# A change to a kernel

A Trainium2 kernel in raw Bass. Each change is traced through the code before it is run; then its result is given, and at the end why.

## The inputs

From the reference program:

~~~python
kernel_name = 'mk_gnn_preln_d4_gnn_r32_793d81'
~~~

The reference program's inputs, by name, type and shape:

~~~text
x: float32 [50000, 128]
src: int32 [25000]
dst: int32 [25000]
edge_attr_4: float32 [25000, 4]
edge_weight: float32 [25000]
L0_gnn_W_self: float32 [2, 128, 128]
L0_gnn_b_self: float32 [2, 128]
L0_gnn_W_neigh: float32 [2, 128, 128]
L0_gnn_b_neigh: float32 [2, 128]
L0_gnn_layer_bias: float32 [2, 128]
L0_gnn_W_agg: float32 [128, 128]
L0_gnn_b_agg: float32 [128]
L1_gnn_W: float32 [128, 128]
L1_gnn_b: float32 [128]
L2_gnn_W_msg1: float32 [260, 128]
L2_gnn_b_msg1: float32 [128]
L2_gnn_W_msg2: float32 [128, 128]
L2_gnn_b_msg2: float32 [128]
L2_gnn_W_z: float32 [256, 128]
L2_gnn_b_z: float32 [128]
L2_gnn_W_r: float32 [256, 128]
L2_gnn_b_r: float32 [128]
L2_gnn_W_h: float32 [256, 128]
L2_gnn_b_h: float32 [128]
L3_gnn_W: float32 [128, 128]
L3_gnn_a: float32 [256]
~~~

## The kernel

This version passes the check below. Parts that the changes do not touch are left out, as marked.

~~~python
from contextlib import ExitStack
import concourse.bass as bass
from concourse import mybir
ALU = mybir.AluOpType
ACT = mybir.ActivationFunctionType
F32 = mybir.dt.float32
I32 = mybir.dt.int32
AX_X = mybir.AxisListType.X
RMAX = bass.bass_isa.ReduceOp.max
RADD = bass.bass_isa.ReduceOp.add
P = 128
D = 128
T = 4
R = 4
GW = P * T
N = 50000
E = 25000
EG = -(-E // GW)
NG = -(-N // GW)
PAD_ROW = N + GW
ZR = -(-(PAD_ROW + 1) // (P * EG))
ROWS = ZR * P * EG
# ... lines 23 to 27 left out
SRC, DST, DST_KEY, SRC_KEY = 0, T, 2 * T, 3 * T
def over_groups(eng, n, *parts, last=0, ring=R):
    R = ring
    latest = max(delay for _, delay in parts)
    ahead = max(0, -min(delay for _, delay in parts))
    first, end = -(-(R + latest) // R) * R, (n - ahead - last) // R * R
# ... lines 34 to 47 left out
def wait_apart(eng, sem, value, passed):
    eng.wait_ge(sem, value)
    eng.sem_inc(passed, 1)
def await_overlapped(eng, stored, g, per_store=16):
    if isinstance(g, int) and g == NG - 1:
        before = g - 1
        eng.wait_ge(stored[before % len(stored)], per_store * (before // len(stored) + 1))
class Chain:
    def __init__(self, eng, sem, per_group, passed):
        self.passed = passed
        self.eng, self.sem, self.per_group, self.n = eng, sem, per_group, per_group
    def start(self, g):
        assert self.n == self.per_group
        self.base, self.n = g * self.per_group, 0
    def done(self, instruction, apart=False):
        instruction.then_inc(self.sem, 1)
        self.n += 1
        if apart:
            wait_apart(self.eng, self.sem, self.base + self.n, self.passed)
        else:
            self.eng.wait_ge(self.sem, self.base + self.n)
def tiled(ap):
    return ap.rearrange("p (j d) -> p j d", j=T)
def rows_of(table, g, w=D):
    first = N - GW if isinstance(g, int) and g == NG - 1 else g * GW
    return table[bass.ds(first, GW), 0:w].rearrange("(p j) d -> p (j d)", j=T)
class Shared:
    def __init__(self, nc, ctx):
        self.nc, self.ctx = nc, ctx
        self.ident = self.keep("ident", [P, P])
        self.before = self.keep("before", [P, GW])
        self.spare = self.keep("spare", [P, T])
# ... lines 80 to 85 stand in the diff
        self.scale = self.keep("scale", [P, NG * T])
        self.eps = self.keep("eps", [P, 1])
        self.junk = self.keep("junk", [P, T, GW])
    def keep(self, name, shape, dt=F32):
        return self.ctx.enter_context(self.nc.sbuf_tensor(name, shape, dt))
    def sem(self, name):
        return self.ctx.enter_context(self.nc.semaphore(name))
class Phase:
# ... lines 94 to 96 left out
    def sb(self, name, shape, dt=F32):
        return self.ctx.enter_context(self.nc.sbuf_tensor(self.tag + name, shape, dt))
    def ps(self, name, shape):
        return self.ctx.enter_context(self.nc.psum_tensor(self.tag + name, shape, F32))
    def sem(self, name):
        self.sems.append(self.nc.alloc_semaphore(name=self.tag + name))
        return self.sems[-1]
    def end(self):
# ... lines 105 to 107 left out
def load_constants(nc, sh, ident, before, spare, counting):
    loaded, cleared = sh.sem("constants_loaded"), sh.sem("zeros_set")
    with nc.Block() as block:
        @block.sync
        def _(sp):
            sp.dma_start(sh.ident[:, :], ident).then_inc(loaded, 16)
            sp.dma_start(sh.before[:, :], before).then_inc(loaded, 16)
            sp.dma_start(sh.spare[:, :], spare).then_inc(loaded, 16)
            sp.dma_start(sh.lanes[:, :], counting[:, 0:P].to_broadcast([P, P])).then_inc(loaded, 16)
# ... lines 117 to 123 left out
NORM_STEPS = 2
def normalise(nc, chain, x, stats, mv, rstd, measured, root_ready, g):
    n = x.shape[1]
    for j in range(n):
        last = nc.vector.bn_stats(stats[:, j, :], x[:, j, :])
    chain.done(last, apart=True)
    for j in range(n):
        last = nc.vector.bn_aggr(mv[:, j, :], stats[:, j, :])
    last.then_inc(measured, 1)
    chain.eng.wait_ge(root_ready, g + 1)
    chain.done(nc.vector.reciprocal(rstd[:, 0:n], rstd[:, 0:n]))
    for j in range(n):
        last = nc.vector.tensor_scalar(x[:, j, :], x[:, j, :], mv[:, j, 0:1], rstd[:, j:j + 1],
                                       ALU.subtract, ALU.mult)
    return last
# ... lines 139 to 167 left out
class Lookup:
    def __init__(self, ph, sh, table, nodes):
        self.sh, self.table, self.nodes = sh, table, nodes
# ... lines 171 to 174 left out
        self.result = ph.sb("result", [P, EG * T])
        self.psE, self.psL = ph.ps("psE", [P, GW]), ph.ps("psL", [P, T, GW])
        self.keys_in, self.placed = ph.sem("all_keys_in"), ph.sem("placed")
        self.marked, self.turned, self.markT_ready = ph.sem("marked"), ph.sem("marks_turned"), ph.sem("markT_ready")
        self.looked, self.found, self.noted = ph.sem("looked"), ph.sem("found"), ph.sem("noted")
    def load(self, sp):
        sp.dma_start(self.keys[:, :], self.nodes).then_inc(self.keys_in, 16)
    def place(self, nc, dve):
# ... lines 183 to 198 left out
    def vector_parts(self, nc, dve):
# ... lines 200 to 215 left out
        def note(g, s, k, back):
            dve.wait_ge(self.found, g + 1)
            nc.vector.tensor_copy(self.result[:, bass.ds(g * T, T)], self.value[:, s, :]).then_inc(self.noted, 1)
# ... lines 219 to 236 left out
    def scalar_parts(self, nc, act):
        def turned_marks(g, s, k, back):
            act.wait_ge(self.turned, g + 1)
            if back == R:
                act.wait_ge(self.looked, g - R + 1)
            nc.scalar.activation(self.markT[:, s, :], self.psE[:, :], ACT.Copy).then_inc(self.markT_ready, 1)
        return ((turned_marks, 1),)
def linear_edges(nc, sh, tag, table, acc, w, weight, ends, dst_rows, scale=None, norm=False, bias=None,
                 clear_first=False, clear_next=None,
                 find_share=None, share=False):
    with ExitStack() as ctx:
        ph = Phase(sh, tag, ctx)
        W, B = ph.sb("weight", [P, D]), ph.sb("bias", [P, D])
        end, key = ph.sb("ends", [P, R, T], I32), ph.sb("keys", [P, R, T], I32)
# ... lines 251 to 253 left out
        hT = ph.sb("hT", [P, GW])
        msg = ph.sb("msg", [P, R, T, w])
        eq = ph.sb("eq", [P, R, block_at(T, T)])
        keyf, count, way = ph.sb("keyf", [P, R, T]), ph.sb("count", [P, T]), ph.sb("way", [P, R, T])
        stats, mv, rstd = ph.sb("stats", [P, T, 6]), ph.sb("mv", [P, T, 2]), ph.sb("rstd", [P, T])
# ... lines 259 to 261 left out
        psT, psM, psS = ph.ps("psT", [P, GW]), ph.ps("psM", [P, GW]), ph.ps("psS", [P, halves, GW])
        if find_share is not None:
            find = Lookup(ph, sh, sh.degree, find_share)
        weights_in = ph.sem("weights_in")
        ends_in = [ph.sem(f"ends_in{s}") for s in range(R)]
        loaded = [ph.sem(f"keys_in{s}") for s in range(R)]
        gathered = [ph.sem(f"rows_gathered{s}") for s in range(R)]
        cleared, next_cleared = ph.sem("acc_cleared"), ph.sem("next_cleared")
        ones_set, own, united, normed = ph.sem("ones_set"), ph.sem("norm_steps"), ph.sem("unite_steps"), ph.sem("rows_normed")
        measured, root_ready = ph.sem("rows_measured"), ph.sem("root_ready")
        turned, hT_ready, product = ph.sem("rows_turned"), ph.sem("hT_ready"), ph.sem("product")
# ... lines 273 to 330 left out
        def _(dve):
# ... lines 332 to 337 left out
            def norm_rows(g, s, k, back):
                norms.start(g)
                dve.wait_ge(gathered[s], (k + 1) * 64)
                normalise(nc, norms, x[:, s], stats, mv, rstd, measured, root_ready, g).then_inc(normed, 1)
# ... lines 342 to 347 left out
            def messages(g, s, k, back):
# ... lines 349 to 352 left out
                if scale is not None:
                    by = factor[:, s, :].unsqueeze(2).to_broadcast([P, T, D])
                    last = nc.vector.tensor_tensor(msg[:, s, :, 0:D], tiled(psM[:, :]), by, ALU.mult)
                else:
                    by = B[:, :].unsqueeze(1).to_broadcast([P, T, D])
                    last = nc.vector.tensor_tensor(msg[:, s, :, 0:D], tiled(psM[:, :]), by, ALU.add)
# ... lines 359 to 430 left out
        self.sh, self.table = sh, table
        self.x, self.stats = ph.sb("all_x", [P, R, 2 * T, D]), ph.sb("all_stats", [P, R, 2 * T, 6])
        self.mv, self.root = ph.sb("all_mv", [P, R, 2 * T, 2]), ph.sb("all_root", [P, R, 2 * T])
        self.loaded = [ph.sem(f"all_rows_in{s}") for s in range(R)]
        self.counted, self.measured, self.rooted, self.kept = (ph.sem(n) for n in (
            "all_counted", "all_measured", "all_rooted", "all_kept"))
    def load(self, sp, g, s, back):
        if back == R:
            sp.wait_ge(self.counted, g - R + 1)
        for half in range(2):
            rows = self.x[:, s, half * T:(half + 1) * T, :].rearrange("p j d -> p (j d)")
            sp.dma_start(rows, rows_of(self.table, g * 2 + half)).then_inc(self.loaded[s], 16)
    def vector_parts(self, nc, dve, passed):
        def count(g, s, k, back):
            dve.wait_ge(self.loaded[s], (k + 1) * 32)
            if back == R:
                dve.wait_ge(self.measured, g - R + 1)
            for j in range(2 * T):
                i = nc.vector.bn_stats(self.stats[:, s, j, :], self.x[:, s, j, :])
            i.then_inc(self.counted, 1)
        def measure(g, s, k, back):
            wait_apart(dve, self.counted, g + 1, passed)
            for j in range(2 * T):
                i = nc.vector.bn_aggr(self.mv[:, s, j, :], self.stats[:, s, j, :])
            i.then_inc(self.measured, 1)
        def keep(g, s, k, back):
            at = bass.ds(g * (2 * T), 2 * T)
            dve.wait_ge(self.measured, g + 1)
            dve.wait_ge(self.rooted, g + 1)
            nc.vector.tensor_copy(self.sh.mean[:, at], self.mv[:, s, :, 0]).then_inc(self.kept, 1)
            nc.vector.reciprocal(self.sh.scale[:, at], self.root[:, s, :]).then_inc(self.kept, 1)
        return count, measure, keep
    def take_root(self, nc, act):
        def take_root(g, s, k, back):
            act.wait_ge(self.measured, g + 1)
            if back == R:
                act.wait_ge(self.kept, 2 * (g - R + 1))
            nc.scalar.activation(self.root[:, s, :], self.mv[:, s, :, 1], ACT.Sqrt, bias=self.sh.eps[:, :]
                                 ).then_inc(self.rooted, 1)
        return take_root
def mlp_edges(nc, sh, tag, table, acc, w1, b1, w2, b2, ends, dst_rows, attrT):
    with ExitStack() as ctx:
        ph = Phase(sh, tag, ctx)
        W1s, W1d, W2, B2 = (ph.sb(n, [P, D]) for n in ("w1_src", "w1_dst", "w2", "b2"))
        W1e, B1 = ph.sb("w1_attr", [T, D]), ph.sb("b1", [P, 1])
        end, key = ph.sb("ends", [P, R, 2 * T], I32), ph.sb("keys", [P, R, T], I32)
# ... lines 477 to 479 left out
        hT, hidden = ph.sb("hT", [P, 2 * GW]), ph.sb("hidden", [P, GW])
        msg = ph.sb("msg", [P, R, T, D])
        eq = ph.sb("eq", [P, R, block_at(T, T)])
        keyf, count, way = ph.sb("keyf", [P, R, T]), ph.sb("count", [P, T]), ph.sb("way", [P, R, T])
        stats, mv, rstd = ph.sb("stats", [P, 2 * T, 6]), ph.sb("mv", [P, 2 * T, 2]), ph.sb("rstd", [P, 2 * T])
        to = ph.sb("to", [P, R, T], I32)
        sums = ph.sb("sums", [P, R, T, D])
        psT, psH, psM, psS = ph.ps("psT", [P, 2 * GW]), ph.ps("psH", [P, GW]), ph.ps("psM", [P, GW]), ph.ps("psS", [P, GW])
        weights_in = ph.sem("weights_in")
        ends_in = [ph.sem(f"ends_in{s}") for s in range(R)]
        loaded = [ph.sem(f"keys_in{s}") for s in range(R)]
        gathered = [ph.sem(f"rows_gathered{s}") for s in range(R)]
        own, united, normed = ph.sem("norm_steps"), ph.sem("unite_steps"), ph.sem("rows_normed")
        measured, root_ready = ph.sem("rows_measured"), ph.sem("root_ready")
        turned, hT_ready, preact = ph.sem("rows_turned"), ph.sem("hT_ready"), ph.sem("preactivation")
        hidden_ready, product, msg_ready = ph.sem("hidden_ready"), ph.sem("product"), ph.sem("msg_ready")
# ... lines 496 to 503 left out
            def load(g, s, k, back):
                if back == R:
                    sp.wait_ge(gathered[s], k * 128)
                sp.dma_start(end[:, s, :], ends[g, :, SRC:SRC + 2 * T]).then_inc(ends_in[s], 16)
                if back == R:
                    sp.wait_ge(msg_ready, 2 * (g - R + 1))
                sp.dma_start(key[:, s, :], ends[g, :, DST_KEY:DST_KEY + T]).then_inc(loaded[s], 16)
                sp.dma_start(row[:, s, :], dst_rows[bass.ds(g, 1), :].to_broadcast([P, GW])).then_inc(loaded[s], 16)
                sp.dma_start(attr[:, s, :], attrT[:, bass.ds(g * GW, GW)]).then_inc(loaded[s], 16)
                every.load(sp, g, s, back)
# ... lines 514 to 545 left out
            def norm_rows(g, s, k, back):
                norms.start(g)
                dve.wait_ge(gathered[s], (k + 1) * 128)
                normalise(nc, norms, x[:, s], stats, mv, rstd, measured, root_ready, g).then_inc(normed, 1)
# ... lines 550 to 619 left out
def gcn_nodes(nc, sh, tag, table, acc, w, weights, biases, out, norm=False, last_layer=None, copy=None):
    R, products = (4, 2) if last_layer else (8, 2)
    with ExitStack() as ctx:
        ph = Phase(sh, tag, ctx)
        n_bias = biases.shape[0]
        W, bias_rows, bias = ph.sb("weights", [P, 2 * D]), ph.sb("bias_rows", [P, n_bias, D]), ph.sb("bias", [P, D])
        x, sums = ph.sb("x", [P, R, T * D]), ph.sb("sums", [P, R, T, w])
        hT = ph.sb("hT", [P, R, GW])
# ... lines 628 to 630 left out
        stats, mv = ph.sb("stats", [P, T, 6]), ph.sb("mv", [P, R, T, 2])
        rstd, minus = ph.sb("rstd", [P, R, T]), ph.sb("minus_mean", [P, R, T])
        psT, psP = ph.ps("psT", [P, GW]), ph.ps("psP", [P, products, T, 2 * D])
# ... lines 634 to 641 left out
        weights_in, spare_cleared = ph.sem("weights_in"), ph.sem("spare_cleared")
# ... lines 643 to 645 left out
        counted, measured, root_ready = ph.sem("counted"), ph.sem("rows_measured"), ph.sem("root_ready")
        inverted, factors_ready, normed = ph.sem("inverted"), ph.sem("factors_ready"), ph.sem("rows_normed")
        neighbours, scaled = ph.sem("neighbours_added"), ph.sem("scaled")
        turned, hT_ready, product = ph.sem("rows_turned"), ph.sem("hT_ready"), ph.sem("product")
        combined, biased, leaked = ph.sem("combined"), ph.sem("biased"), ph.sem("leaked")
        turned2, h2T_ready, product2 = ph.sem("turned2"), ph.sem("h2T_ready"), ph.sem("product2")
        added, finished = ph.sem("added"), ph.sem("finished")
# ... lines 653 to 667 left out
            def load(g, s, k, back):
                if back == R:
                    sp.wait_ge(turned, g - R + 1)
                    sp.wait_ge(neighbours, g - R + 1)
                    if norm:
                        sp.wait_ge(degree_set, g - R + 1)
                sp.dma_start(x[:, s, :], rows_of(table, g)).then_inc(loaded[s], 16)
                sp.dma_start(sums[:, s, :, :].rearrange("p j d -> p (j d)"), rows_of(acc, g, w)).then_inc(loaded[s], 16)
# ... lines 676 to 683 left out
        def _(dve):
            passed = ph.sem("dve_waits_passed")
# ... lines 686 to 690 left out
            def count(g, s, k, back):
                dve.wait_ge(loaded[s], (k + 1) * 32)
                if back:
                    dve.wait_ge(measured, g)
                for j in range(T):
                    i = nc.vector.bn_stats(stats[:, j, :], x[:, s, j * D:(j + 1) * D])
                i.then_inc(counted, 1)
            def measure(g, s, k, back):
                wait_apart(dve, counted, g + 1, passed)
                for j in range(T):
                    i = nc.vector.bn_aggr(mv[:, s, j, :], stats[:, j, :])
                i.then_inc(measured, 1)
            def invert(g, s, k, back):
                dve.wait_ge(root_ready, g + 1)
                nc.vector.reciprocal(rstd[:, s, :], rstd[:, s, :]).then_inc(inverted, 1)
            def centre(g, s, k, back):
                dve.wait_ge(inverted, g + 1)
                nc.vector.scalar_tensor_tensor(minus[:, s, :], mv[:, s, :, 0], -1.0, rstd[:, s, :], ALU.mult, ALU.mult
                                               ).then_inc(factors_ready, 1)
# ... lines 710 to 757 left out
            else:
                over_groups(dve, NG, (totals, 0), (add_neighbours, 1), (shares, 0), (combine, 1), (leak, 2), (add_rest, 4),
                            ring=R)
        @block.gpsimd
        def _(pool):
            passed = ph.sem("pool_waits_passed")
# ... lines 764 to 782 left out
        def _(pe):
            pe.wait_ge(weights_in, n_weights)
            def turn(g, s, k, back):
# ... lines 786 to 794 left out
            def multiply(g, s, k, back):
# ... lines 796 to 819 left out
        def _(act):
            def take_root(g, s, k, back):
                act.wait_ge(measured, g + 1)
                nc.scalar.activation(rstd[:, s, :], mv[:, s, :, 1], ACT.Sqrt, bias=sh.eps[:, :]).then_inc(root_ready, 1)
            def normalise(g, s, k, back):
                act.wait_ge(factors_ready, g + 1)
                for j in range(T):
                    c = slice(j * D, (j + 1) * D)
                    i = nc.scalar.activation(x[:, s, c], x[:, s, c], ACT.Relu, scale=rstd[:, s, j:j + 1],
                                             bias=minus[:, s, j:j + 1])
                i.then_inc(normed, 1)
            def transposed(g, s, k, back):
                act.wait_ge(turned, g + 1)
                if back == R:
                    act.wait_ge(product, g - R + 1)
                nc.scalar.activation(hT[:, s, :], psT[:, :], ACT.Copy).then_inc(hT_ready, 1)
            def split_leaky(g, s, k, back):
                act.wait_ge(biased, g + 1)
                nc.scalar.activation(part[:, s, :], h[:, s, :], ACT.Relu, scale=1 - SLOPE)
                nc.scalar.activation(h[:, s, :], h[:, s, :], ACT.Copy, scale=SLOPE).then_inc(scaled, 1)
            def transposed2(g, s, k, back):
# ... lines 841 to 843 left out
                nc.scalar.activation(h2T[:, s, :], psT2[:, :], ACT.Copy).then_inc(h2T_ready, 1)
            def store(g, s, k, back):
                await_overlapped(act, stored, g, per_store)
                if last_layer:
                    act.wait_ge(finished, g + 1)
                    act.dma_start(rows_of(out, g), new[:, s, :]).then_inc(stored[s], 16)
                    act.dma_start(rows_of(copy, g), new[:, s, :]).then_inc(stored[s], 16)
                else:
                    act.wait_ge(leaked, g + 1)
                    act.dma_start(rows_of(out, g), h[:, s, :]).then_inc(stored[s], 16)
            if last_layer:
                over_groups(act, NG, (transposed, 0), (transposed2, 3), (store, 5), ring=R)
            else:
# ... lines 857 to 863 stand in the diff
        W = {n: ph.sb("w" + n, [P, 2, D]) for n in "zrh"}
        B = {n: ph.sb("b" + n, [P, 1]) for n in "zrh"}
# ... lines 866 to 871 stand in the diff
        normed = ph.sem("rows_normed")
        turned, acc_turned, hT_ready, aT_ready = (ph.sem(n) for n in ("turned", "acc_turned", "hT_ready", "aT_ready"))
        z_in, r_in, z_ready, r_ready = (ph.sem(n) for n in ("z_in", "r_in", "z_ready", "r_ready"))
        reset, cand, cand_ready = (ph.sem(n) for n in ("reset", "candidate", "candidate_ready"))
        mixing, back_turned, added = ph.sem("mixing"), ph.sem("back_turned"), ph.sem("added")
        block = ctx.enter_context(nc.Block())
        @block.sync
        def _(sp):
# ... lines 880 to 885 stand in the diff
            def load(g, s, k, back):
                if back == R:
                    sp.wait_ge(added, g - R + 1)
                    sp.wait_ge(acc_turned, g - R + 1)
                sp.dma_start(x[:, s, :], rows_of(table, g)).then_inc(loaded[s], 16)
                sp.dma_start(sums[:, s, :], rows_of(acc, g)).then_inc(loaded[s], 16)
            over_groups(sp, NG, (load, 0), ring=R)
            sp.wait_ge(spare_cleared, 32)
# ... lines 894 to 899 stand in the diff
                    dve.wait_ge(turned, g - R + 1)
                for j in range(T):
                    c, at = slice(j * D, (j + 1) * D), bass.ds(g * T + j, 1)
                    i = nc.vector.tensor_scalar(xn[:, s, c], x[:, s, c], sh.mean[:, at], sh.scale[:, at],
                                                ALU.subtract, ALU.mult)
                i.then_inc(normed, 1)
            def reset_h(g, s, k, back):
                dve.wait_ge(r_ready, g + 1)
                nc.vector.tensor_tensor(r[:, s, :], r[:, s, :], hT[:, s, :], ALU.mult).then_inc(reset, 1)
            def add(g, s, k, back):
# ... lines 910 to 917 stand in the diff
            def mix(g, s, k, back):
                pool.wait_ge(cand_ready, g + 1)
                pool.wait_ge(z_ready, g + 1)
                nc.gpsimd.tensor_tensor(t[:, s, :], t[:, s, :], hT[:, s, :], ALU.subtract).then_inc(mixing, 1)
                pool.wait_ge(mixing, g * 3 + 1)
                nc.gpsimd.tensor_tensor(t[:, s, :], t[:, s, :], z[:, s, :], ALU.mult).then_inc(mixing, 1)
                pool.wait_ge(mixing, g * 3 + 2)
                nc.gpsimd.tensor_tensor(t[:, s, :], t[:, s, :], hT[:, s, :], ALU.add).then_inc(mixing, 1)
# ... lines 926 to 932 stand in the diff
                    pe.wait_ge(aT_ready, g)
                for j in range(T):
                    i = pe.transpose(psA[:, j * P:(j + 1) * P], sums[:, s, j * D:(j + 1) * D], sh.ident[:, :])
                i.then_inc(acc_turned, 1)
                pe.wait_ge(normed, g + 1)
                if back:
                    pe.wait_ge(hT_ready, g)
                for j in range(T):
                    i = pe.transpose(psH[:, j * P:(j + 1) * P], xn[:, s, j * D:(j + 1) * D], sh.ident[:, :])
                i.then_inc(turned, 1)
            def gates(g, s, k, back):
                pe.wait_ge(hT_ready, g + 1)
                pe.wait_ge(aT_ready, g + 1)
                for n, ps, read, done in (("r", psR, r_ready, r_in), ("z", psZ, z_ready, z_in)):
# ... lines 947 to 949 left out
                    pe.matmul(ps[:, :], W[n][:, 1, :], aT[:, s, :], start=False, stop=True).then_inc(done, 1)
            def candidate(g, s, k, back):
# ... lines 952 to 955 left out
                pe.matmul(psC[:, :], W["h"][:, 0, :], r[:, s, :], start=False, stop=True).then_inc(cand, 1)
            def turn_back(g, s, k, back):
                pe.wait_ge(mixing, (g + 1) * 3)
                if back:
                    pe.wait_ge(added, g)
                for j in range(T):
                    i = pe.transpose(psO[:, j * D:(j + 1) * D], t[:, s, j * P:(j + 1) * P], sh.ident[:, :])
                i.then_inc(back_turned, 1)
# ... lines 964 to 970 stand in the diff
                    act.wait_ge(cand, g - R + 1)
                    act.wait_ge(mixing, (g - R + 1) * 3)
                nc.scalar.activation(aT[:, s, :], psA[:, :], ACT.Copy).then_inc(aT_ready, 1)
                act.wait_ge(turned, g + 1)
                nc.scalar.activation(hT[:, s, :], psH[:, :], ACT.Relu).then_inc(hT_ready, 1)
            def squash(g, s, k, back):
# ... lines 977 to 980 left out
                nc.scalar.activation(r[:, s, :], psR[:, :], ACT.Sigmoid, bias=B["r"][:, :]).then_inc(r_ready, 1)
                act.wait_ge(z_in, g + 1)
                nc.scalar.activation(z[:, s, :], psZ[:, :], ACT.Sigmoid, bias=B["z"][:, :]).then_inc(z_ready, 1)
            def bend(g, s, k, back):
                act.wait_ge(cand, g + 1)
# ... lines 986 to 999 stand in the diff
        logit = keep.sb("logit", [P, EG * T])
# ... lines 1001 to 1031 stand in the diff
                passed = ph.sem("pool_waits_passed")
# ... lines 1033 to 1041 stand in the diff
            @block.vector
# ... lines 1043 to 1107 stand in the diff
            top, all_top, minus, total, all_total, inverse = (ph.sb(n, [P, 1]) for n in (
                "top", "all_top", "minus_top", "total", "all_total", "inverse"))
            pad_in, steps = ph.sem("outside_in"), ph.sem("steps")
            block = inner.enter_context(nc.Block())
            @block.sync
            def _(sp):
                sp.dma_start(pad[:, :], outside).then_inc(pad_in, 16)
            @block.vector
            def _(dve):
                passed = ph.sem("dve_waits_passed")
                dve.wait_ge(pad_in, 16)
                nc.vector.tensor_tensor(logit[:, :], logit[:, :], pad[:, :], ALU.add).then_inc(steps, 1)
                dve.wait_ge(steps, 1)
                nc.vector.reduce_max(top[:, :], logit[:, :], AX_X).then_inc(steps, 1)
                dve.wait_ge(steps, 5)
                nc.vector.reciprocal(inverse[:, :], all_total[:, :]).then_inc(steps, 1)
                dve.wait_ge(steps, 6)
                nc.vector.tensor_scalar(weight[:, :], weight[:, :], inverse[:, 0:1], None, ALU.mult).then_inc(steps, 1)
                dve.wait_ge(steps, 7)
            @block.gpsimd
            def _(pool):
                passed = ph.sem("pool_waits_passed")
# ... lines 1130 to 1141 left out
        with ExitStack() as inner:
# ... lines 1143 to 1146 left out
            keyf, count, way = ph.sb("keyf", [P, R, T]), ph.sb("count", [P, T]), ph.sb("way", [P, R, T])
# ... lines 1148 to 1154 left out
            def _(sp):
                def load(g, s, k, back):
                    if back == R:
                        sp.wait_ge(msg_ready, 2 * (g - R + 1))
                    sp.dma_start(key[:, s, :], ends[g, :, SRC_KEY:SRC_KEY + T]).then_inc(loaded[s], 16)
                    sp.dma_start(row[:, s, :], src_rows[bass.ds(g, 1), :].to_broadcast([P, GW])).then_inc(loaded[s], 16)
                over_groups(sp, EG, (load, 0))
            @block.vector
            def _(dve):
                passed = ph.sem("dve_waits_passed")
# ... lines 1165 to 1199 left out
            def _(pool):
                passed = ph.sem("pool_waits_passed")
                def scatter(g, s, k, back):
                    pool.wait_ge(sums_ready, g + 1)
                    wait_apart(pool, msg_ready, 2 * (g + 1), passed)
                    if back:
                        wait_apart(pool, landed, g * 64, passed)
# ... lines 1207 to 1214 left out
def gnn_stack(nc, a, out):
    h1, x1, x2 = dram(nc, "h1", N), dram(nc, "x1", N), dram(nc, "x2", PAD_ROW + 1)
    acc1 = dram(nc, "acc1", ROWS, CW)
    acc2, acc4 = dram(nc, "acc2", ROWS), dram(nc, "acc4", ROWS)
    x, ends, dst_rows, ew = a["x"], a["ends"], a["dst_rows"], a["edge_factor"]
    with ExitStack() as ctx:
        sh = Shared(nc, ctx)
        load_constants(nc, sh, a["ident"], a["before"], a["spare"], a["counting"])
        linear_edges(nc, sh, "edges1_", x, acc1, CW, a["gcn_w"][0, :, D:2 * D], ends, dst_rows, scale=ew, norm=True,
                     clear_first=True, clear_next=acc2)
        gcn_nodes(nc, sh, "nodes1_", x, acc1, CW, a["gcn_w"][0], a["gcn_b"][0], h1, norm=True)
        linear_edges(nc, sh, "edges2_", h1, acc2, D, a["gcn_w"][1, :, D:2 * D], ends, dst_rows, scale=ew, clear_next=acc4,
                     find_share=a["dst_by_tile"])
        gcn_nodes(nc, sh, "nodes2_", h1, acc2, D, a["gcn_w"][1], a["gcn_b"][1], x1,
                  last_layer=(x, a["agg_wT"], a["agg_b"]), copy=x2)
# ... lines 1230 to 1237 stand in the diff
           L3_gnn_W, L3_gnn_a):
    import numpy as np
    import concourse.bacc as bacc
    from concourse.bass_utils import run_bass_kernel_spmd
    def padded(v, fill):
        return np.concatenate([np.asarray(v), np.full((EG * GW - E,) + v.shape[1:], fill, v.dtype)])
# ... lines 1244 to 1247 left out
    arrays = {
        "x": x,
        "ends": np.concatenate([by_tile(v) for v in (padded(src, 0), padded(dst, 0), dst_key, src_key)], 2),
# ... lines 1251 to 1260 left out
        "gcn_w": np.concatenate([np.transpose(L0_gnn_W_self, (0, 2, 1)), np.transpose(L0_gnn_W_neigh, (0, 2, 1))], 2),
        "gcn_b": np.stack([L0_gnn_b_self, L0_gnn_b_neigh, L0_gnn_layer_bias], 1),
        "agg_wT": np.transpose(L0_gnn_W_agg), "agg_b": np.reshape(L0_gnn_b_agg, (1, D)),
        "mean_wT": np.transpose(L1_gnn_W), "mean_b": np.reshape(L1_gnn_b, (1, D)),
        "w_msg1": L2_gnn_W_msg1, "b_msg1": np.reshape(L2_gnn_b_msg1, (D, 1)),
        "w_msg2": L2_gnn_W_msg2, "b_msg2": np.reshape(L2_gnn_b_msg2, (1, D)),
# ... lines 1267 to 1273 stand in the diff
    for name, v in arrays.items():
        v = np.ascontiguousarray(v)
        given[f"in_{name}"] = v
        aps[name] = nc.dram_tensor(f"in_{name}", v.shape, mybir.dt.from_np(v.dtype), kind="ExternalInput").ap()
    out = nc.dram_tensor("out", (PAD_ROW + 1, D), F32, kind="ExternalOutput").ap()
    gnn_stack(nc, aps, out)
    result = run_bass_kernel_spmd(nc, [given], core_ids=[0])
    return result.results[0]["out"][0:N]
~~~

## The check

Each version is built for the chip and then run in the instruction-level simulator with its race detector on. The run must end, and the outputs must be finite and agree with the reference within bounds. A version can fail by a data race, a semaphore race, a deadlock, NaN or inf, wrong values, a read of memory that it has not written, or a refusal by the build. The simulator fills memory that was never written with NaN and refuses most reads of bytes that still belong to an earlier tile.

## Change 1, to the kernel above

~~~diff
--- before.py
+++ after.py
@@ -80,6 +80,7 @@
         self.zeros = self.keep("zeros", [P, ZW])
         self.degree = self.keep("degree", [P, NG * T])
         self.share = self.keep("share", [P, EG * T])
+        self.score = self.keep("score", [P, NG * T])
         self.lanes = self.keep("lanes", [P, P])
         self.columns = self.keep("columns", [P, NG * T])
         self.mean = self.keep("mean", [P, NG * T])
@@ -857,7 +858,7 @@
                 over_groups(act, NG, (take_root, 0), (split_leaky, 6), (transposed, 3), (normalise, 2), (store, 8), ring=R)
             for s in range(R):
                 act.wait_ge(stored[s], per_store * -(-(NG - s) // R))
-def gated_nodes(nc, sh, tag, table, acc, wz, wr, wh, bz, br, bh, out):
+def gated_nodes(nc, sh, tag, table, acc, wz, wr, wh, bz, br, bh, out, wT, a_source):
     R = 6
     with ExitStack() as ctx:
         ph = Phase(sh, tag, ctx)
@@ -866,6 +867,14 @@
         x, sums, xn = (ph.sb(n, [P, R, T * D]) for n in ("x", "sums", "xn"))
         hT, aT, z, r, t, new = (ph.sb(n, [P, R, GW]) for n in ("hT", "aT", "z", "r", "t", "new"))
         psH, psA, psZ, psR, psC, psO = (ph.ps(n, [P, GW]) for n in ("psH", "psA", "psZ", "psR", "psC", "psO"))
+        WT, A, spread, U = ph.sb("wT", [P, D]), ph.sb("a", [P, 1]), ph.sb("spread", [P, D]), ph.sb("u", [P, D])
+        stats, mv = ph.sb("stats", [P, R, T, 6]), ph.sb("mv", [P, R, T, 2])
+        minus, dots = ph.sb("minus_mean", [P, R, T]), ph.sb("dots", [P, R, T])
+        above, variance = ph.sb("above_mean", [P, R, T * D]), ph.sb("variance", [P, NG * T])
+        psU = ph.ps("psU", [P, D])
+        spread_set, u_in, u_set, scores_steps = (ph.sem(n) for n in ("spread_set", "u_in", "u_set", "scores_steps"))
+        counted, measured, centred = ph.sem("counted"), ph.sem("measured"), ph.sem("centred")
+        above_ready, dotted, noted = ph.sem("above_ready"), ph.sem("dotted"), ph.sem("noted")
         weights_in, spare_cleared = ph.sem("weights_in"), ph.sem("spare_cleared")
         loaded = [ph.sem(f"rows_in{s}") for s in range(R)]
         stored = [ph.sem(f"stored{s}") for s in range(R)]
@@ -880,6 +889,8 @@
             for n, w, b in (("z", wz, bz), ("r", wr, br), ("h", wh, bh)):
                 sp.dma_start(W[n][:, :, :], w.rearrange("(c p) d -> p c d", p=P)).then_inc(weights_in, 16)
                 sp.dma_start(B[n][:, :], b).then_inc(weights_in, 16)
+            sp.dma_start(WT[:, :], wT).then_inc(weights_in, 16)
+            sp.dma_start(A[:, :], a_source).then_inc(weights_in, 16)
             sp.dma_start(out[N:PAD_ROW, :].rearrange("(p r) d -> p (r d)", p=P), sh.zeros[:, 0:T * D]
                          ).then_inc(spare_cleared, 16)
             sp.dma_start(out[PAD_ROW:PAD_ROW + 1, :], sh.zeros[0:1, 0:D]).then_inc(spare_cleared, 16)
@@ -894,6 +905,11 @@
         @block.vector
         def _(dve):
             passed = ph.sem("dve_waits_passed")
+            dve.wait_ge(weights_in, 128)
+            nc.vector.tensor_copy(spread[:, :], A[:, 0:1].to_broadcast([P, D])).then_inc(spread_set, 1)
+            dve.wait_ge(u_in, 1)
+            nc.vector.tensor_copy(U[:, :], psU[:, :]).then_inc(u_set, 1)
+            dve.wait_ge(u_set, 1)
             def norm_rows(g, s, k, back):
                 dve.wait_ge(loaded[s], (k + 1) * 32)
                 if back == R:
@@ -910,8 +926,47 @@
                 dve.wait_ge(back_turned, g + 1)
                 if back == R:
                     dve.wait_ge(stored[s], k * 16)
+                    dve.wait_ge(above_ready, g - R + 1)
                 nc.vector.tensor_tensor(new[:, s, :], psO[:, :], x[:, s, :], ALU.add).then_inc(added, 1)
-            over_groups(dve, NG, (norm_rows, 0), (reset_h, 1), (add, 4), ring=R)
+            def count(g, s, k, back):
+                dve.wait_ge(added, g + 1)
+                if back == R:
+                    dve.wait_ge(measured, g - R + 1)
+                for j in range(T):
+                    i = nc.vector.bn_stats(stats[:, s, j, :], new[:, s, j * D:(j + 1) * D])
+                i.then_inc(counted, 1)
+            def measure(g, s, k, back):
+                if back == R:
+                    dve.wait_ge(centred, 2 * (g - R + 1))
+                wait_apart(dve, counted, g + 1, passed)
+                for j in range(T):
+                    i = nc.vector.bn_aggr(mv[:, s, j, :], stats[:, s, j, :])
+                i.then_inc(measured, 1)
+            def centre(g, s, k, back):
+                dve.wait_ge(measured, g + 1)
+                if back == R:
+                    dve.wait_ge(above_ready, g - R + 1)
+                nc.vector.tensor_scalar(minus[:, s, :], mv[:, s, :, 0], -1.0, None, ALU.mult).then_inc(centred, 1)
+                nc.vector.tensor_copy(variance[:, bass.ds(g * T, T)], mv[:, s, :, 1]).then_inc(centred, 1)
+            def dot(g, s, k, back):
+                dve.wait_ge(above_ready, g + 1)
+                if back == R:
+                    dve.wait_ge(noted, g - R + 1)
+                for j in range(T):
+                    i = nc.vector.scalar_tensor_tensor(sh.junk[:, j, 0:D], above[:, s, j * D:(j + 1) * D], 1.0, U[:, :],
+                                                       ALU.mult, ALU.mult, accum_out=dots[:, s, j:j + 1])
+                i.then_inc(dotted, 1)
+            def note(g, s, k, back):
+                dve.wait_ge(dotted, g + 1)
+                nc.vector.tensor_copy(sh.score[:, bass.ds(g * T, T)], dots[:, s, :]).then_inc(noted, 1)
+            over_groups(dve, NG, (norm_rows, 0), (reset_h, 1), (add, 4), (dot, 7), (count, 5), (centre, 6), (note, 7),
+                        (measure, 5), ring=R)
+            dve.wait_ge(noted, NG)
+            dve.wait_ge(scores_steps, 1)
+            nc.vector.reciprocal(variance[:, :], variance[:, :]).then_inc(scores_steps, 1)
+            dve.wait_ge(scores_steps, 2)
+            nc.vector.tensor_tensor(sh.score[:, :], sh.score[:, :], variance[:, :], ALU.mult).then_inc(scores_steps, 1)
+            dve.wait_ge(scores_steps, 3)
         @block.gpsimd
         def _(pool):
             passed = ph.sem("pool_waits_passed")
@@ -926,7 +981,9 @@
             over_groups(pool, NG, (mix, 0), ring=R)
         @block.tensor
         def _(pe):
-            pe.wait_ge(weights_in, 96)
+            pe.wait_ge(weights_in, 128)
+            pe.wait_ge(spread_set, 1)
+            pe.matmul(psU[:, :], spread[:, :], WT[:, :], start=True, stop=True).then_inc(u_in, 1)
             def turn(g, s, k, back):
                 pe.wait_ge(loaded[s], (k + 1) * 32)
                 if back:
@@ -964,7 +1021,7 @@
             over_groups(pe, NG, (gates, 1), (turn, 0), (candidate, 2), (turn_back, 4), ring=R)
         @block.scalar
         def _(act):
-            act.wait_ge(weights_in, 96)
+            act.wait_ge(weights_in, 128)
             def transposed(g, s, k, back):
                 act.wait_ge(acc_turned, g + 1)
                 if back == R:
@@ -986,14 +1043,24 @@
                 if back == R:
                     act.wait_ge(back_turned, g - R + 1)
                 nc.scalar.activation(t[:, s, :], psC[:, :], ACT.Tanh, bias=B["h"][:, :]).then_inc(cand_ready, 1)
+            def above_mean(g, s, k, back):
+                act.wait_ge(centred, 2 * g + 1)
+                if back == R:
+                    act.wait_ge(dotted, g - R + 1)
+                for j in range(T):
+                    c = slice(j * D, (j + 1) * D)
+                    i = nc.scalar.activation(above[:, s, c], new[:, s, c], ACT.Relu, bias=minus[:, s, j:j + 1])
+                i.then_inc(above_ready, 1)
             def store(g, s, k, back):
                 await_overlapped(act, stored, g)
                 act.wait_ge(added, g + 1)
                 act.dma_start(rows_of(out, g), new[:, s, :]).then_inc(stored[s], 16)
-            over_groups(act, NG, (transposed, 0), (squash, 1), (bend, 2), (store, 5), ring=R)
+            over_groups(act, NG, (transposed, 0), (squash, 1), (bend, 2), (store, 5), (above_mean, 7), ring=R)
+            act.wait_ge(centred, 2 * NG)
+            nc.scalar.activation(variance[:, :], variance[:, :], ACT.Sqrt, bias=sh.eps[:, :]).then_inc(scores_steps, 1)
             for s in range(R):
                 act.wait_ge(stored[s], 16 * -(-(NG - s) // R))
-def attend(nc, sh, tag, table, w, wT, a_cols, ends, src_rows, outside):
+def attend(nc, sh, tag, table, w, wT, a_dst, sources, ends, src_rows, outside):
     with ExitStack() as ctx:
         keep = Phase(sh, tag, ctx)
         values = keep.sb("values", [P, EG, T * D])
@@ -1001,31 +1068,32 @@
         weight = keep.sb("weight", [P, EG * T])
         with ExitStack() as inner:
             ph = Phase(sh, tag, inner)
-            W, WT, A = ph.sb("w", [P, D]), ph.sb("wT", [P, D]), ph.sb("a", [P, 2])
-            spread, U = ph.sb("spread", [P, 2, D]), ph.sb("u", [P, 2, D])
-            end = ph.sb("ends", [P, R, 2 * T], I32)
-            x = ph.sb("x", [P, R, 2 * T, D])
-            hT, product_junk = ph.sb("hT", [P, GW]), ph.sb("dots", [P, R, 2 * T, D])
-            score = ph.sb("score", [P, R, 2 * T])
-            stats, mv, rstd = ph.sb("stats", [P, 2 * T, 6]), ph.sb("mv", [P, 2 * T, 2]), ph.sb("rstd", [P, 2 * T])
-            psT, psM, psU = ph.ps("psT", [P, GW]), ph.ps("psM", [P, GW]), ph.ps("psU", [P, 2, D])
-            weights_in, spread_set, u_in, u_set = (ph.sem(n) for n in ("weights_in", "spread_set", "u_in", "u_set"))
+            W, WT, A = ph.sb("w", [P, D + 1]), ph.sb("wT", [P, D]), ph.sb("a", [P, 1])
+            end = ph.sb("ends", [P, R, T], I32)
+            x, hT = ph.sb("x", [P, R, T, D]), ph.sb("hT", [P, 2, GW])
+            stats, mv = ph.sb("stats", [P, R, T, 6]), ph.sb("mv", [P, R, T, 2])
+            rstd, minus = ph.sb("rstd", [P, R, T]), ph.sb("minus_mean", [P, R, T])
+            psT, psM = ph.ps("psT", [P, GW]), ph.ps("psM", [P, 2, GW])
+            product_rows = psM[:, :, 0:2 * (D + 1)].rearrange("p q (j d) -> p q j d", j=2)
+            find = Lookup(ph, sh, sh.score, sources)
+            weights_in, column_in, column_set = ph.sem("weights_in"), ph.sem("column_in"), ph.sem("column_set")
             ends_in = [ph.sem(f"ends_in{s}") for s in range(R)]
             gathered = [ph.sem(f"rows_gathered{s}") for s in range(R)]
-            own, measured, root_ready = ph.sem("norm_steps"), ph.sem("rows_measured"), ph.sem("root_ready")
-            normed, turned, hT_ready = ph.sem("rows_normed"), ph.sem("rows_turned"), ph.sem("hT_ready")
-            product, values_ready = ph.sem("product"), ph.sem("values_ready")
-            scored, logits_set = ph.sem("scored"), ph.sem("logits_set")
+            counted, measured, root_ready = ph.sem("counted"), ph.sem("rows_measured"), ph.sem("root_ready")
+            inverted, factors_ready, normed = ph.sem("inverted"), ph.sem("factors_ready"), ph.sem("rows_normed")
+            turned, hT_ready, product = ph.sem("rows_turned"), ph.sem("hT_ready"), ph.sem("product")
+            values_ready, scores_kept, logits_set = ph.sem("values_ready"), ph.sem("scores_kept"), ph.sem("logits_set")
             block = inner.enter_context(nc.Block())
             @block.sync
             def _(sp):
-                sp.dma_start(W[:, :], w).then_inc(weights_in, 16)
+                sp.dma_start(W[:, 0:D], w).then_inc(weights_in, 16)
                 sp.dma_start(WT[:, :], wT).then_inc(weights_in, 16)
-                sp.dma_start(A[:, :], a_cols).then_inc(weights_in, 16)
+                sp.dma_start(A[:, :], a_dst).then_inc(weights_in, 16)
+                find.load(sp)
                 def load(g, s, k, back):
                     if back == R:
-                        sp.wait_ge(gathered[s], k * 128)
-                    sp.dma_start(end[:, s, :], ends[g, :, SRC:SRC + 2 * T]).then_inc(ends_in[s], 16)
+                        sp.wait_ge(gathered[s], k * 64)
+                    sp.dma_start(end[:, s, :], ends[g, :, DST:DST + T]).then_inc(ends_in[s], 16)
                 over_groups(sp, EG, (load, 0))
             @block.gpsimd
             def _(pool):
@@ -1033,9 +1101,8 @@
                 def gather(g, s, k, back):
                     pool.wait_ge(ends_in[s], (k + 1) * 16)
                     if back == R:
-                        pool.wait_ge(turned, g - R + 1)
-                        wait_apart(pool, scored, g - R + 1, passed)
-                    for j in range(2 * T):
+                        wait_apart(pool, turned, g - R + 1, passed)
+                    for j in range(T):
                         at = bass.IndirectOffsetOnAxis(ap=end[:, s, j:j + 1], axis=0)
                         pool.indirect_dma_start(x[:, s, j, :], None, table, at).then_inc(gathered[s], 16)
                 over_groups(pool, EG, (gather, 0))
@@ -1043,65 +1110,82 @@
             def _(dve):
                 passed = ph.sem("dve_waits_passed")
                 dve.wait_ge(weights_in, 48)
-                for c in range(2):
-                    i = nc.vector.tensor_copy(spread[:, c, :], A[:, c:c + 1].to_broadcast([P, D]))
-                i.then_inc(spread_set, 1)
-                dve.wait_ge(u_in, 1)
-                nc.vector.tensor_copy(U[:, :, :], psU[:, :, :]).then_inc(u_set, 1)
-                dve.wait_ge(u_set, 1)
-                norms = Chain(dve, own, NORM_STEPS, passed)
-                def norm_rows(g, s, k, back):
-                    norms.start(g)
-                    dve.wait_ge(gathered[s], (k + 1) * 128)
-                    normalise(nc, norms, x[:, s], stats, mv, rstd, measured, root_ready, g).then_inc(normed, 1)
-                    dve.wait_ge(normed, g + 1)
+                dve.wait_ge(column_in, 1)
+                nc.vector.tensor_copy(W[:, D:D + 1], psT[:, 0:1]).then_inc(column_set, 1)
+                find.place(nc, dve)
+                def count(g, s, k, back):
+                    dve.wait_ge(gathered[s], (k + 1) * 64)
                     if back == R:
-                        dve.wait_ge(logits_set, g - R + 1)
-                    for j in range(2 * T):
-                        i = nc.vector.scalar_tensor_tensor(product_junk[:, s, j, :], x[:, s, j, :], 0.0, U[:, j // T, :],
-                                                           ALU.max, ALU.mult, accum_out=score[:, s, j:j + 1])
-                    i.then_inc(scored, 1)
-                def logits(g, s, k, back):
-                    dve.wait_ge(scored, g + 1)
-                    nc.vector.tensor_tensor(logit[:, bass.ds(g * T, T)], score[:, s, 0:T], score[:, s, T:2 * T], ALU.add
-                                            ).then_inc(logits_set, 1)
-                over_groups(dve, EG, (norm_rows, 0), (logits, 1))
+                        dve.wait_ge(measured, g - R + 1)
+                    for j in range(T):
+                        i = nc.vector.bn_stats(stats[:, s, j, :], x[:, s, j, :])
+                    i.then_inc(counted, 1)
+                def measure(g, s, k, back):
+                    wait_apart(dve, counted, g + 1, passed)
+                    for j in range(T):
+                        i = nc.vector.bn_aggr(mv[:, s, j, :], stats[:, s, j, :])
+                    i.then_inc(measured, 1)
+                def invert(g, s, k, back):
+                    dve.wait_ge(root_ready, g + 1)
+                    nc.vector.reciprocal(rstd[:, s, :], rstd[:, s, :]).then_inc(inverted, 1)
+                def centre(g, s, k, back):
+                    dve.wait_ge(inverted, g + 1)
+                    nc.vector.scalar_tensor_tensor(minus[:, s, :], mv[:, s, :, 0], -1.0, rstd[:, s, :],
+                                                   ALU.mult, ALU.mult).then_inc(factors_ready, 1)
+                def keep_scores(g, s, k, back):
+                    dve.wait_ge(product, g + 1)
+                    nc.vector.tensor_copy(logit[:, bass.ds(g * T, T)].rearrange("p (q j) -> p q j", q=2),
+                                          product_rows[:, :, :, D]).then_inc(scores_kept, 1)
+                over_groups(dve, EG, (count, 0), (invert, 1), (keep_scores, 3), (measure, 0), (centre, 1),
+                            *find.vector_parts(nc, dve))
+                dve.wait_ge(find.noted, EG)
+                dve.wait_ge(scores_kept, EG)
+                nc.vector.tensor_tensor(logit[:, :], logit[:, :], find.result[:, :], ALU.add).then_inc(logits_set, 1)
+                dve.wait_ge(logits_set, 1)
             @block.tensor
             def _(pe):
                 pe.wait_ge(weights_in, 48)
-                pe.wait_ge(spread_set, 1)
-                for c in range(2):
-                    i = pe.matmul(psU[:, c, :], spread[:, c, :], WT[:, :], start=True, stop=True)
-                i.then_inc(u_in, 1)
+                pe.matmul(psT[:, 0:1], WT[:, :], A[:, :], start=True, stop=True).then_inc(column_in, 1)
+                pe.wait_ge(column_set, 1)
                 def turn(g, s, k, back):
                     pe.wait_ge(normed, g + 1)
                     if back:
                         pe.wait_ge(hT_ready, g)
                     for j in range(T):
-                        i = pe.transpose(psT[:, j * P:(j + 1) * P], x[:, s, T + j, :], sh.ident[:, :])
+                        i = pe.transpose(psT[:, j * P:(j + 1) * P], x[:, s, j, :], sh.ident[:, :])
                     i.then_inc(turned, 1)
                 def multiply(g, s, k, back):
                     pe.wait_ge(hT_ready, g + 1)
                     if back:
                         pe.wait_ge(values_ready, g)
+                        pe.wait_ge(scores_kept, g)
                     for j in range(T):
-                        i = pe.matmul(psM[:, j * D:(j + 1) * D], hT[:, j * P:(j + 1) * P], W[:, :], start=True, stop=True)
+                        i = pe.matmul(product_rows[:, j // 2, j % 2, :], hT[:, s % 2, j * P:(j + 1) * P], W[:, :],
+                                      start=True, stop=True)
                     i.then_inc(product, 1)
-                over_groups(pe, EG, (turn, 0), (multiply, 0))
+                over_groups(pe, EG, (multiply, 2), *find.tensor_parts(pe), (turn, 1))
             @block.scalar
             def _(act):
+                def take_root(g, s, k, back):
+                    act.wait_ge(measured, g + 1)
+                    nc.scalar.activation(rstd[:, s, :], mv[:, s, :, 1], ACT.Sqrt, bias=sh.eps[:, :]).then_inc(root_ready, 1)
+                def normalise(g, s, k, back):
+                    act.wait_ge(factors_ready, g + 1)
+                    for j in range(T):
+                        i = nc.scalar.activation(x[:, s, j, :], x[:, s, j, :], ACT.Relu, scale=rstd[:, s, j:j + 1],
+                                                 bias=minus[:, s, j:j + 1])
+                    i.then_inc(normed, 1)
                 def transposed(g, s, k, back):
-                    act.wait_ge(measured, g + 1)
-                    nc.scalar.activation(rstd[:, :], mv[:, :, 1], ACT.Sqrt, bias=sh.eps[:, :]).then_inc(root_ready, 1)
                     act.wait_ge(turned, g + 1)
-                    if back:
-                        act.wait_ge(product, g)
-                    nc.scalar.activation(hT[:, :], psT[:, :], ACT.Relu).then_inc(hT_ready, 1)
+                    if back >= 2:
+                        act.wait_ge(product, g - 1)
+                    nc.scalar.activation(hT[:, s % 2, :], psT[:, :], ACT.Copy).then_inc(hT_ready, 1)
                 def keep_values(g, s, k, back):
                     act.wait_ge(product, g + 1)
-                    nc.scalar.activation(values[:, bass.ds(g, 1), :].rearrange("p o d -> p (o d)"), psM[:, :], ACT.Copy
-                                         ).then_inc(values_ready, 1)
-                over_groups(act, EG, (transposed, 0), (keep_values, 0))
+                    nc.scalar.activation(values[:, bass.ds(g, 1), :].rearrange("p o (q j d) -> p (o q) j d", q=2, j=2),
+                                         product_rows[:, :, :, 0:D], ACT.Copy).then_inc(values_ready, 1)
+                over_groups(act, EG, (take_root, 0), (keep_values, 3), (transposed, 2), *find.scalar_parts(nc, act),
+                            (normalise, 1))
         with ExitStack() as inner:
             ph = Phase(sh, tag + "softmax_", inner)
             pad = ph.sb("outside", [P, EG * T])
@@ -1230,8 +1314,9 @@
         linear_edges(nc, sh, "edges3_", x1, x2, D, a["mean_wT"], ends, dst_rows, norm=True, bias=a["mean_b"], share=True)
         mlp_edges(nc, sh, "edges4_", x2, acc4, a["w_msg1"], a["b_msg1"], a["w_msg2"], a["b_msg2"], ends, dst_rows,
                   a["attrT"])
-        gated_nodes(nc, sh, "nodes4_", x2, acc4, a["w_z"], a["w_r"], a["w_h"], a["b_z"], a["b_r"], a["b_h"], out)
-        attend(nc, sh, "attend_", out, a["att_w"], a["att_wT"], a["att_a"], ends, a["src_rows"], a["outside"])
+        gated_nodes(nc, sh, "nodes4_", x2, acc4, a["w_z"], a["w_r"], a["w_h"], a["b_z"], a["b_r"], a["b_h"], out,
+                    a["att_wT"], a["att_a_src"])
+        attend(nc, sh, "attend_", out, a["att_w"], a["att_wT"], a["att_a_dst"], a["src_by_tile"], ends, a["src_rows"], a["outside"])
 def kernel(x, src, dst, edge_attr_4, edge_weight, L0_gnn_W_self, L0_gnn_b_self, L0_gnn_W_neigh, L0_gnn_b_neigh,
            L0_gnn_layer_bias, L0_gnn_W_agg, L0_gnn_b_agg, L1_gnn_W, L1_gnn_b, L2_gnn_W_msg1, L2_gnn_b_msg1,
            L2_gnn_W_msg2, L2_gnn_b_msg2, L2_gnn_W_z, L2_gnn_b_z, L2_gnn_W_r, L2_gnn_b_r, L2_gnn_W_h, L2_gnn_b_h,
@@ -1267,7 +1352,8 @@
         "w_z": L2_gnn_W_z, "b_z": np.reshape(L2_gnn_b_z, (D, 1)),
         "w_r": L2_gnn_W_r, "b_r": np.reshape(L2_gnn_b_r, (D, 1)),
         "w_h": L2_gnn_W_h, "b_h": np.reshape(L2_gnn_b_h, (D, 1)),
-        "att_w": L3_gnn_W, "att_wT": np.transpose(L3_gnn_W), "att_a": np.reshape(L3_gnn_a, (2, D)).T,
+        "att_w": L3_gnn_W, "att_wT": np.transpose(L3_gnn_W),
+        "att_a_src": np.reshape(L3_gnn_a[:D], (D, 1)), "att_a_dst": np.reshape(L3_gnn_a[D:], (D, 1)),
     }
     nc = bacc.Bacc("TRN2", target_bir_lowering=False, num_devices=1)
     given, aps = {}, {}
~~~

### Trace

1. Diff in order.
- Shared: `score` [P, 392], 1,568 bytes.
- gated_nodes: new buffers (`above` is 12 KiB), `psU`, ten semaphores, two weight DMAs, a DVE/PE/DVE prologue for `U`, DVE parts count, measure, centre, dot, note, Act part above_mean, and a tail on `variance` and `score`.
- attend: source rows are no longer gathered. A `Lookup` on `sh.score` replaces them. `W` gains column 128, `psM` has two banks, the norm is split over DVE and Act, `hT` has two slots.
- Call sites and host arrays: `att_a_src`, `att_a_dst`, and a use of `a["src_by_tile"]`.

2. Weights in gated_nodes. Six DMAs give 96 and two more give 128; DVE, PE and Act all wait 128. `spread_set` precedes the matmul, `u_in` the PSUM copy, `u_set` the first dot. `spread.T @ WT` puts sum_p a[p]·W[n,p] in column n of every partition, which is (W a). PSUM is six 2 KiB tiles plus 512 bytes, within eight banks.

3. Do the new DVE parts deadlock with Act? At trip i DVE runs norm_rows(i), reset_h(i-1), add(i-4), dot(i-7), count(i-5), centre(i-6), note(i-7), measure(i-5). The body of `over_groups` is partly left out; its delays are read as group i minus delay, in listed order. dot(i-7) needs above_mean(i-7), at Act trip i, which needs `centred` 2(i-7)+1 from DVE trip i-1. Act trip i otherwise needs PE trip i, and that needs norm_rows(i), which DVE issues before dot. PE turn_back(i-4) needs `added` i-4, from DVE trip i-1. Trip 7: dot(0) needs Act trip 7, which needs centre(0) at DVE trip 6. No cycle appears.

4. Slot reuse with R=6. `new` slot 0 is rewritten by add(6) after `stored[0]` 16 (store 0), `above_ready` 1 (above_mean 0), and count(0), which DVE awaited through `counted`. `above` waits `dotted` 1 at g=6. `dots` waits `noted` 1. `mv` waits `centred` 2, so both reads of group 0 are done. `minus` waits `above_ready` 1. `stats` waits `measured` 1. `sh.junk` is rewritten by dot(g+1) only after note(g) waited `dotted`. Each reuse has its own line.

5. Is a wait on `centred` ambiguous? centre gives two increments, minus first and variance second, both on DVE, whose queue the Trainium skill's PSUM page calls strict FIFO. The value 2g+1 therefore means minus(g). The Act tail waits 196 before Sqrt over all of `variance`; DVE waits `scores_steps` 1, then 2, then 3. All 392 columns of `variance` and `score` are written by groups 0 to 97.

6. Arithmetic. relu(x−m)·U times 1/sqrt(var+eps) equals relu((x−m)·rstd)·U, since rstd is positive. The source uses a[:D] and the destination a[D:], matching the old column order SRC then DST. The attend matmul `WT.T @ A` is W a, placed in column D.

7. Column order in `score`. The last group starts at N−GW, so its columns overlap group 96 in nodes. How `Lookup.place` maps nodes to columns is left out; `sh.mean` and `sh.scale` follow the same overlapped layout. The unseen mapping is not judged.

8. `a["src_by_tile"]`: the diff does not add it and no printed line defines it. Lines 1251 to 1260 of the array list are left out, so this stays open.

9. attend prologue. `W[:, 0:D]`, WT and A give 48. PE writes `psT[:, 0:1]`, DVE copies it to `W[:, D:D+1]`, and PE waits `column_set` before any transpose overwrites psT or any multiply reads W. PSUM: psT 2 KiB, psM 4, psE 2, psL 8, total 16 KiB, exactly eight banks. Each product is 129 columns; two fill 258 of 512, inside one bank. `start=True` on both clears bits only, and nothing accumulates.

10. attend ordering, R=4. Gather of group 4 waits `turned` 1, which follows normalise(0), itself after count(0) and centre(0). DVE count(4) waits that gather, so the rewrites of `mv` and `minus` in slot 0 come after Act's reads. `rstd` slot 0 is rewritten by take_root(4), after measure(4). `gathered` rises 4·16=64 per group, matching `(k+1) * 64` and `k * 64`. hT slot s%2 is rewritten after `product` g−1, so multiply(g−2) is done. psT waits `hT_ready` g.

11. Deadlock in attend? DVE trip i needs take_root(i-1) and multiply(i-3), both of trip i-1. Act trip i needs measure(i), centre(i-1), PE turn(i-2) and multiply(i-3). PE trip i runs multiply(i-2), needing transposed(i-2), keep_values(i-3), keep_scores(i-3) of trip i; then lookup parts; then turn(i-1), needing normalise(i-1). Act's turned_marks sits before normalise, and PE's lookup parts sit before turn, so the listed order agrees. The lookup delays are left out.

12. Do DVE and Act read psM's banks together? The skill's PSUM page says read against read on one bank collides. keep_scores(g) and keep_values(g) both wait `product` g+1. At Act trip g+3, take_root(g+3) comes first and waits `measured` g+4. DVE lists keep_scores before measure, so keep_scores(g) of trip g+3 precedes that increment. In the steady part the two reads are ordered.

13. The tail: EG=49, so take_root ends at group 48. keep_values(46), (47), (48) run at trips 49 to 51 with no take_root ahead. No printed line orders them with keep_scores of the same group, and both read banks of psM. No write is involved and PE's next write waits for both, so the bytes are stable. It is a bank conflict by the chip's rule; whether a detector of unordered accesses counts two reads is not shown.

14. Access shapes. keep_values writes [P,2,2,128] from the same shape, and (o q) merges because o's step 512 is 2·256. keep_scores reads strides 512 and 129 from PSUM as its single PSUM input. No GpSimd access touches PSUM. The final add of `find.result` waits `noted` 49 and `scores_kept` 49.

15. Weighing. Counts, slot reuse and arithmetic hold on the printed lines. The open points are the read pair on psM in the last three groups and the unseen `src_by_tile`; the first would fail as B, the second as H. The riskiest new access is DVE's read of psM beside Act's, closed for most groups by `act.wait_ge(measured, g + 1)`, while PE's overwrite is closed by `pe.wait_ge(scores_kept, g)`. The forecast is a pass, with a bank conflict as the chief rival.

Verdict before the run: it passes the check (chance of passing: 64 in 100).

### Result

The version failed with a data race.

~~~text
PsumBankConflict: PSUM bank conflict (core 0): Activation READ(attend_psM) and the earlier DVE READ(attend_psM) both use PSUM bank 1, partitions 0-31, and nothing orders them: the earlier instruction is DVE instruction #12849 and engine Activation is only synchronized with DVE instructions through #12846.
Prior Instruction I-15411 : DVE TensorCopy wait:S[attend_product]>=47 out=[dt.float32@attend_logit_set+184:[[196, 128], [1, 4]]] in=[dt.float32@attend_psM_set+128:[[1024, 128], [512, 2], [129, 2]]]  update:S[attend_scores_kept]++1
Current Instruction I-16013 : ACT Activation wait:S[attend_product]>=47 out=[dt.float32@attend_values_set+23552:[[25088, 128], [1, 512]]] in=[dt.float32@attend_psM_set:[[1024, 128], [512, 2], [129, 2], [1, 128]], 0, 1, 0] func=ActivationFunctionType.Copy  update:S[attend_values_ready]++1
~~~

## Trying a fix

Step 13 found it: `product` >= 47 on both sides is group 46, I-15411 is DVE's `keep_scores` and I-16013 Act's `keep_values`, both reading `attend_psM`. `keep_values` has to wait for `scores_kept` of its own group; the other reads of `psM` are already separated by `multiply`.

~~~diff
--- before.py
+++ after.py
@@ -1183,4 +1183,5 @@
                 def keep_values(g, s, k, back):
                     act.wait_ge(product, g + 1)
+                    act.wait_ge(scores_kept, g + 1)
                     nc.scalar.activation(values[:, bass.ds(g, 1), :].rearrange("p o (q j d) -> p (o q) j d", q=2, j=2),
                                          product_rows[:, :, :, 0:D], ACT.Copy).then_inc(values_ready, 1)
~~~

The new wait orders Act's read after DVE's in every group, and `multiply` orders the next group's reads after both. A cycle is unlikely: `keep_scores` stands before `measure`, whose count Act already awaits in steady trips. `scores_kept` rises once per group, and its next increment follows PE's wait on the earlier one. The remaining risk is a fault in the softmax, scatter or final values that this stop hid. Chance of passing: 87 in 100.

The patched version passed the check.

The pass confirms that the missing order was the reported fault and that nothing hidden behind it fails this check; the patched version was not run on a chip. The patch cures the fault: `act.wait_ge(scores_kept, g + 1)` puts each `keep_values` read after the `keep_scores` read of its group. It gives up the overlap of those two reads, which was itself the fault, and no part of the change. In steady trips the order was already there.

## Why change 1 failed

The deciding rule is on the Trainium skill's PSUM page: two engines may not access one bank and quadrant together, reads against reads included.

Before the change Act's `keep_values` was the one reader of `psM`, and DVE read `psU` instead, so no order between readers was needed.

An overlap on a chip would be harmful: that page measured ScalarE-read with VectorE-read raising `PSUM_COLLISION`, with mostly wrong data.

The trace in hindsight. Step 13 reached the fault, then discounted it with "No write is involved", "the bytes are stable", and "whether a detector of unordered accesses counts two reads is not shown". Step 12 had already stated that read against read on one bank collides, and step 13 itself named "a bank conflict by the chip's rule". Stable bytes are no defence, since colliding readers mostly get wrong data.

Step 15 then called it a "chief rival" to a pass, although the missing order could be read from the part lists, `act.wait_ge(product, g + 1)`, `dve.wait_ge(product, g + 1)` and `EG` = 49. The forecast should have been a failure by a data race.

Step 8's doubt about `src_by_tile` did not materialise: the failing version was built and simulated, and the patched version passed with that use unchanged. Step 12's steady-trip ordering holds as far as the message shows. Step 11's "The lookup delays are left out" is too wide: `scalar_parts` prints delay 1 for `turned_marks`, and only the delays of the vector and tensor parts are left out.

To carry over. When a change lets ScalarE and VectorE both read one PSUM bank in the same 32-partition quadrant, find the semaphore that orders the two reads, and recheck it in the pipeline's drain trips, where a part with a smaller delay has ended and its wait no longer stands in front. Read against read counts.
